# A change to a kernel

A Trainium2 kernel in Tile for eight cores. Each change is traced through the code before it is run; then its result is given, and at the end why.

## The inputs

From the reference program:

~~~python
kernel_name = 'mk_adaln_d1_jaxref_r4_6d898b'
~~~

The reference program's inputs, by name, type and shape, before any split over the cores:

~~~text
L0_attn_x: bfloat16 [2, 2048, 256]
L0_attn_qkv_w: bfloat16 [768, 256]
L0_attn_qkv_b: bfloat16 [768]
L0_attn_proj_w: bfloat16 [256, 256]
L0_attn_proj_b: bfloat16 [256]
L0_ffn_gate_w: bfloat16 [8, 256]
L0_ffn_gate_b: bfloat16 [8]
L0_ffn_expert_bias: bfloat16 [8]
L0_ffn_w1: bfloat16 [8, 256, 1024]
L0_ffn_b1: bfloat16 [8, 1024]
L0_ffn_w2: bfloat16 [8, 1024, 256]
L0_ffn_b2: bfloat16 [8, 256]
L0_c: bfloat16 [2, 256]
L0_wmod: bfloat16 [256, 1536]
~~~

## The kernel

This version passes the check below. Parts that the changes do not touch are left out, as marked.

~~~python
from collections import deque
from contextlib import ExitStack
import ml_dtypes
import numpy as np
import concourse.bass as bass
from concourse import mybir
F32 = mybir.dt.float32
BF16 = mybir.dt.bfloat16
F16 = mybir.dt.float16
I32 = mybir.dt.int32
U32 = mybir.dt.uint32
U16 = mybir.dt.uint16
ALU = mybir.AluOpType
ACT = mybir.ActivationFunctionType
AX = mybir.AxisListType
N = 2048
D = 256
H = 16
HD = 16
E = 8
DFF = 1024
NQ = 512
NB = 4
NSEL = 6
NG = E + 1
LMIN = 1e-30
ROWS = 80
OFF = 240.0
GAPMAX = 500.0
def input_shard_spec():
    return {"L0_attn_x": ("core_a", None, None), "L0_c": ("core_a", None)}
def _tables():
    pos = np.arange(N, dtype=np.float64)
    inv = 1.0 / 10000.0 ** (np.arange(0, HD, 2, dtype=np.float64) / HD)
    ang = pos[None, :] * np.repeat(inv, 2)[:, None]
    cos, sin = np.cos(ang), np.sin(ang)
    sgn = np.where(np.arange(HD) % 2 == 0, -1.0, 1.0)[:, None]
    t = np.stack([np.tile(cos, (8, 1)), np.tile(sgn * sin, (8, 1))], 1)
    return np.concatenate([t, t], 2).astype(np.float16)
def _consts():
    ident = np.eye(128, dtype=np.float32)
    swap = np.zeros((128, 128), np.float32)
# ... lines 43 to 46 left out
    for r in range(128):
# ... lines 48 to 51 left out
        m4[r, r // 32] = 1
    seg = (np.arange(128) % 16).astype(np.float32)[:, None]
    iota = np.tile(np.arange(8, dtype=np.float32), (128, 1))
    c16 = np.concatenate([ident, sel.reshape(128, 256), blk, m4], 1).astype(np.float16)
    cb = np.concatenate([ident, swap, bn, blk], 1).astype(ml_dtypes.bfloat16)
    slot = np.arange(128)[:, None] + 128 * np.arange(NG)[None, :]
    c32 = np.concatenate([ident, seg, iota, slot], 1).astype(np.float32)
    cl = np.concatenate([np.triu(np.ones((128, 128)), 1), np.ones((128, 128))], 1).astype(ml_dtypes.bfloat16)
    slots = np.tile(np.arange(128 * NG), (128, 1)).astype(np.float16)
    return c16, cb, c32, cl, slots
def kernel(tc, ins, outs):
    nc = tc.nc
    out = outs[0]
    x = ins["L0_attn_x"]
    qkv_w, qkv_b = ins["L0_attn_qkv_w"], ins["L0_attn_qkv_b"]
    proj_w, proj_b = ins["L0_attn_proj_w"], ins["L0_attn_proj_b"]
    gate_w, gate_b, ebias = ins["L0_ffn_gate_w"], ins["L0_ffn_gate_b"], ins["L0_ffn_expert_bias"]
    w1, b1, w2, b2 = ins["L0_ffn_w1"], ins["L0_ffn_b1"], ins["L0_ffn_w2"], ins["L0_ffn_b2"]
    c, wmod = ins["L0_c"], ins["L0_wmod"]
    tab_d = nc.inline_tensor(_tables(), name="ropetab")
    k16, kbf, k32, kl, ksl = _consts()
    c16_d = nc.inline_tensor(k16, name="const16")
    cb_d = nc.inline_tensor(kbf, name="constbf")
    c32_d = nc.inline_tensor(k32, name="const32")
    cl_d = nc.inline_tensor(kl, name="constl")
    slots_d = nc.inline_tensor(ksl, name="slots")
    ones_d = nc.inline_tensor(np.full((4, 4 * N), 64.0, np.float16), name="ones64")
    pid = nc.sync.partition_id()
    with ExitStack() as es:
        cp = es.enter_context(tc.sbuf_pool(name="const", bufs=1))
        wp = es.enter_context(tc.sbuf_pool(name="work", bufs=2))
        pp = es.enter_context(tc.sbuf_pool(name="probs", bufs=4))
        es2 = ExitStack()
        ep = es2.enter_context(tc.sbuf_pool(name="early", bufs=2))
        ps_o = es.enter_context(tc.psum_pool(name="ps_o", bufs=1))
        ps_m = es.enter_context(tc.psum_pool(name="ps_m", bufs=2))
        ps_a = es.enter_context(tc.psum_pool(name="ps_a", bufs=1))
        es_s = [ExitStack()]
        es.callback(lambda: es_s[0].close())
        ps_s = [es_s[0].enter_context(tc.psum_pool(name="ps_s", bufs=2))]
        turn = [0]
        def mm_tile(shape, dt=F32, name="mm"):
            if turn[0] is not None:
                turn[0] += 1
                if turn[0] % 3 == 0:
                    return ps_a.tile(shape, dt, name="acc", tag="acc")
            return ps_m.tile(shape, dt, name=name, tag="mm")
        def big_tile(shape, dt=F32):
            return ps_s[0].tile(shape, dt, name="S", tag="S")
        rows = []
        def to_rows(on):
            es_s[0].close()
            es_s[0] = ExitStack()
            rows.clear()
            if on:
                pool = es_s[0].enter_context(tc.psum_pool(name="ps_r", bufs=1))
                rows.append(pool.tile([128, 4, 2, 2, 128], F32, name="R"))
            else:
                ps_s[0] = es_s[0].enter_context(tc.psum_pool(name="ps_s2", bufs=2))
        xts = [(cp if i == 0 else ep).tile([128, 4, D], BF16, name="xt%d" % i, bufs=1) for i in range(4)]
        tab = ep.tile([128, 2, N], F16, name="tab", bufs=1)
        joff = (pid % 4) * 512
        def load_x(i):
            off = ((pid + i) % 4) * 512
            nc.sync.dma_start(out=xts[i][:],
                              in_=x[0, bass.ds(off, 512), :].rearrange("(t p) d -> p t d", p=128))
        def load_tab(i):
            nc.sync.dma_start(out=tab[:, :, 512 * i:512 * i + 512], in_=tab_d[:, :, bass.ds(joff + 512 * i, 512)])
        ct = cp.tile([128, 2], BF16, name="ct")
        nc.scalar.dma_start(out=ct[:], in_=c.rearrange("o (k p) -> p (o k)", p=128))
        load_x(0)
        wmA = ep.tile([128, 2, 512], BF16, name="wmA", bufs=1)
        nc.scalar.dma_start(out=wmA[:], in_=wmod[:, 0:512].rearrange("(k p) n -> p k n", p=128))
        cb = cp.tile([128, 520], BF16, name="cb")
        nc.scalar.dma_start(out=cb[:], in_=cb_d[:, :])
        c16 = cp.tile([128, 396], F16, name="c16")
        nc.scalar.dma_start(out=c16[:], in_=c16_d[:, :])
        qw = ep.tile([128, 6, D], BF16, name="qw", bufs=1)
# ... lines 130 to 132 left out
        qb = cp.tile([128, 6], BF16, name="qb")
# ... lines 134 to 142 left out
        c32 = cp.tile([128, 146], F32, name="c32")
        ident, segc, iota = c32[:, 0:128], c32[:, 128:129], c32[:, 129:137]
        slotc = c32[:, 137:146]
        cl = cp.tile([128, 256], BF16, name="cl")
        ltri, onesb = cl[:, 0:128], cl[:, 128:256]
        slots, xw, every, perms, xnb = [], [], [], [], []
        kk = cp.tile([128, 4, N], F16, name="kk")
        va = cp.tile([128, 16, H, 17], BF16, name="va")
        w1t = [cp.tile([128, 2, DFF], BF16, name="w1_%d" % e) for e in range(4)]
        w2t = [cp.tile([128, 8, D], BF16, name="w2_%d" % e) for e in range(4)]
        hz = cp.tile([128, 512], BF16, name="hz")
        phalf = cp.tile([128, 64], F32, name="phalf")
        sil = cp.tile([128, 2], F32, name="sil")
        th = cp.tile([128, 2], F32, name="th")
        sp = cp.tile([128, 2, 2], BF16, name="sp")
        def silu():
            nc.vector.tensor_scalar(out=th[:], in0=th[:], scalar1=1.0, scalar2=0.5, op0=ALU.add, op1=ALU.mult)
            nc.vector.tensor_mul(sil[:], th[:], ct[:])
            nc.vector.tensor_copy(sp[:, :, 0], sil[:])
            nc.vector.tensor_sub(sp[:, :, 1], sil[:], sp[:, :, 0])
        mcol = cp.tile([128, 4, 2], F32, name="mcol")
        def mod_cols(wm, base, at):
            mps = mm_tile([128, 2, 2, 2])
            for w in range(2):
                for oc in range(2):
                    for kc in range(2):
                        o = base + w * 256 + oc * 128
                        nc.tensor.matmul(mps[:, w, oc, :], lhsT=wm[:, kc, o:o + 128], rhs=sp[:, kc, :],
                                         start=(kc == 0), stop=(kc == 1))
            nc.vector.tensor_reduce(out=mcol[:, at:at + 2, :], in_=mps[:], axis=AX.X, op=ALU.add)
            nc.vector.tensor_scalar(out=mcol[:, at + 1, :], in0=mcol[:, at + 1, :], scalar1=1.0, scalar2=None, op0=ALU.add)
        sa, ca1, sb, cb1 = (mcol[:, i, :] for i in range(4))
        wqk = ep.tile([128, 2, 2, 2, 2, 128], F16, name="wqk", bufs=1)
        bqk = cp.tile([128, 2, 2, 2], F32, name="bqk")
        wv = ep.tile([128, 2, D], F16, name="wv", bufs=1)
        def prep_qk(w, hf):
            p_ = big_tile([128, 2, 256])
            for kc in range(2):
                nc.tensor.matmul(p_[:, kc, :], lhsT=qw[:, 2 * w + hf, kc * 128:(kc + 1) * 128], rhs=cb[:, 0:256],
                                 start=True, stop=True)
            nc.scalar.copy(out=wqk[:, :, w, hf], in_=p_[:].rearrange("p k (s f) -> p k s f", s=2))
        def prep_mm1():
            p_ = big_tile([128, 2, 2, 256])
            for w in range(2):
                for kc in range(2):
                    nc.tensor.matmul(p_[:, w, kc, :], lhsT=qw[:, 2 * w + 1, kc * 128:(kc + 1) * 128], rhs=cb[:, 0:256],
                                     start=True, stop=True)
            return p_
        def prep_copy1(p_):
            for w in range(2):
                nc.scalar.copy(out=wqk[:, :, w, 1], in_=p_[:, w].rearrange("p k (s f) -> p k s f", s=2))
        def prep_bias():
            bps = mm_tile([128, 2, 2, 2])
            for w in range(2):
                for hf in range(2):
                    for s in range(2):
                        nc.tensor.matmul(bps[:, w, hf, s:s + 1], lhsT=cb[:, s * 128:(s + 1) * 128],
                                         rhs=qb[:, 2 * w + hf: 2 * w + hf + 1], start=True, stop=True)
            nc.vector.tensor_copy(bqk[:], bps[:])
        def prep_v():
            p_ = big_tile([128, 2, 256], BF16)
            for kc in range(2):
                for rt in range(2):
                    nc.tensor.transpose(p_[:, kc, rt * 128:(rt + 1) * 128], qw[:, 4 + rt, kc * 128:(kc + 1) * 128], identb)
            nc.scalar.copy(out=wv[:], in_=p_[:])
        hT = ep.tile([128, 2, N], F16, name="hT", bufs=1)
        kpk = cp.tile([128, 2, N], F16, name="kpk")
        qpk = cp.tile([128, 2, NQ], F16, name="qpk")
        qq = cp.tile([128, NB, 4, 128], F16, name="qq")
        def ln_stats(src, n, tag):
            st = wp.tile([128, n, 6], F32, name=tag + "st")
            mv = wp.tile([128, n, 2], F32, name=tag + "mv")
            for t in range(n):
                nc.vector.bn_stats(out=st[:, t, :], in_=src[:, t, :])
            for t in range(n):
                nc.vector.bn_aggr(out=mv[:, t, :], in_=st[:, t, :])
            rs = wp.tile([128, n], F32, name=tag + "rs")
            nc.vector.tensor_scalar(out=rs[:], in0=mv[:, :, 1], scalar1=1e-5, scalar2=None, op0=ALU.add)
            nc.gpsimd.tensor_tensor(out=rs[:], in0=rs[:], in1=phalf[:, 32:32 + n], op=ALU.pow)
            return mv, rs
        lns = {}
        def do_stats(i):
            lns[i] = ln_stats(xts[i][:], 4, "a")
        def do_norm(i):
            mv, rs = lns[i]
            hn = ep.tile([128, 4, D], F16, name="hn")
            for t in range(4):
                nc.vector.tensor_scalar(out=hn[:, t, :], in0=xts[i][:, t, :], scalar1=mv[:, t, 0:1],
                                        scalar2=rs[:, t:t + 1], op0=ALU.subtract, op1=ALU.mult)
            lns[i] = []
            for kc in range(2):
                p_ = mm_tile([128, 512], F16)
                for t in range(4):
                    nc.tensor.transpose(p_[:, t * 128:(t + 1) * 128], hn[:, t, kc * 128:(kc + 1) * 128], ident16)
                lns[i].append(p_)
        def do_hT(i):
            for kc in range(2):
                nc.scalar.activation(out=hT[:, kc, 512 * i:512 * i + 512], in_=lns[i][kc][:], func=ACT.Identity,
                                     scale=ca1[:, kc:kc + 1], bias=sa[:, kc:kc + 1])
        ropes = {}
        def rope_mm(w, hf, i, big=True):
            raw = ep.tile([128, 2, 512], F16, name="raw", bufs=3)
            if big:
                p_ = big_tile([128, 2, 512])
                ps = [p_[:, s, :] for s in range(2)]
            else:
                ps = [mm_tile([128, 512])[:] for s in range(2)]
            for s in range(2):
# ... lines 251 to 255 left out
            ropes[w, hf, i] = raw
        def rope_rot(w, hf, i, dst, sq, e1=None, e2=None):
            raw = ropes[w, hf, i]
            (e1 or nc.vector).tensor_mul(sq, raw[:, 0, :], raw[:, 0, :])
            if e2 is not None:
                e2.tensor_mul(raw[:, 0, :], raw[:, 0, :], tab[:, 0, 512 * i:512 * i + 512])
                e2.tensor_mul(raw[:, 1, :], raw[:, 1, :], tab[:, 1, 512 * i:512 * i + 512])
            else:
                nc.vector.tensor_mul(raw[:], raw[:], tab[:, :, 512 * i:512 * i + 512])
            (e2 or nc.vector).tensor_add(dst, raw[:, 0, :], raw[:, 1, :])
        ksqs = {}
        def k_rot(i, hf, e1=None):
            cols = slice(512 * i, 512 * i + 512)
            ksqs[i] = ep.tile([128, 512], BF16, name="ksq")
            rope_rot(1, hf, i, kpk[:, hf, cols], ksqs[i][:], e1)
            for gg in range(2):
                for j in range(4):
                    nc.sync.dma_start(out=kk[32 * j:32 * j + 16, 2 * hf + gg, cols],
                                      in_=kpk[64 * gg + 16 * j:64 * gg + 16 * j + 16, hf, cols])
        def k_norm(i, nps):
            ksv = ksqs[i][:].rearrange("p (i s) -> p s i", s=16)
            for s in range(16):
                nc.tensor.matmul(nps[:, 32 * i:32 * i + 32], lhsT=bnb[:, 128 - s:256 - s], rhs=ksv[:, s, :],
                                 start=(s == 0), stop=(s == 15))
        def do_q(hf):
            rope_mm(0, hf, 0)
            rope_rot(0, hf, 0, qpk[:, hf, :], qsq[:, hf, :])
        qsq = cp.tile([128, 2, NQ], BF16, name="qsq")
        def do_v(i):
            p_ = big_tile([128, 4, 256])
            for t in range(4):
                kt = 4 * i + t
                for kc in range(2):
                    nc.tensor.matmul(p_[:, t, :], lhsT=hT[:, kc, kt * 128:(kt + 1) * 128], rhs=wv[:, kc, :],
                                     start=(kc == 0), stop=(kc == 1))
            nc.scalar.copy(out=va[:, 4 * i:4 * i + 4, :, 0:16], in_=p_[:].rearrange("p t (h d) -> p t h d", h=H))
        kbds = [cp.tile([128, 8, 16 * NSEL], F16, name="kbd%d" % hf) for hf in range(2)]
        t2s = [cp.tile([128, 8], F32, name="t2_%d" % hf) for hf in range(2)]
        def sel_keys(hf, nps):
            top = wp.tile([128, 8], F32, name="top")
            tix = wp.tile([128, 8], U32, name="tix")
            nc.vector.max_with_indices(top[:], tix[:], nps[:])
            gix = wp.tile([128, NSEL], U16, name="gix")
            nc.vector.tensor_scalar(out=gix[:], in0=tix[:, 0:NSEL], scalar1=16.0, scalar2=segc, op0=ALU.mult, op1=ALU.add)
            ksel = wp.tile([128, 16 * NSEL], F16, name="ksel")
            rest = wp.tile([128, 1], F32, name="rest")
# ... lines 302 to 306 left out
            tcol = wp.tile([128, 128], F32, name="tcol")
# ... lines 308 to 316 left out
        def spread_q(qbd, g, src):
            nc.vector.tensor_mul(qbd[:, g], src.unsqueeze(1).to_broadcast([128, 4, 128]),
                                 m4.unsqueeze(2).to_broadcast([128, 4, 128]))
        qbds = {0: wp.tile([128, 4, 4, 128], F16, name="qbd")}
        def next_q(b):
            qbds[b] = wp.tile([128, 4, 4, 128], F16, name="qbd")
            for g in range(4):
                spread_q(qbds[b], g, qq[:, b, g, :])
                yield
        def shift_rows(hf, b0, nb):
            q_ = mm_tile([128, nb, 8])
            for t in range(nb):
                nc.tensor.matmul(q_[:, t, :], lhsT=qsq[:, hf, (b0 + t) * 128:(b0 + t + 1) * 128], rhs=blkb,
                                 start=True, stop=True)
            z = zall[:, b0:b0 + nb, 8 * hf:8 * hf + 8]
            qn = wp.tile([128, nb, 8], F32, name="qn%d" % nb)
            qf = qn[:].rearrange("p t h -> p (t h)")
            nc.vector.tensor_scalar(out=qn[:], in0=q_[:], scalar1=1e-6, scalar2=None, op0=ALU.add)
            if hf == 0 and nb == 1:
                nc.gpsimd.tensor_tensor(out=qf, in0=qf, in1=phalf[:, 0:8 * nb], op=ALU.pow)
            else:
                y = wp.tile([128, 8 * nb], F32, name="ny%d" % nb)
                t_ = wp.tile([128, 8 * nb], F32, name="nt%d" % nb)
                nc.vector.tensor_scalar(out=t_[:].bitcast(I32), in0=qf.bitcast(I32), scalar1=1, scalar2=None,
                                        op0=ALU.arith_shift_right)
                nc.vector.tensor_scalar(out=y[:].bitcast(I32), in0=t_[:].bitcast(I32), scalar1=-1.0,
                                        scalar2=float(0x5F3759DF), op0=ALU.mult, op1=ALU.add)
                for _ in range(2):
                    nc.vector.tensor_mul(t_[:], y[:], y[:])
                    nc.vector.scalar_tensor_tensor(out=t_[:], in0=t_[:], scalar=-0.5, in1=qf, op0=ALU.mult, op1=ALU.mult)
                    nc.vector.scalar_tensor_tensor(out=y[:], in0=t_[:], scalar=1.5, in1=y[:], op0=ALU.add, op1=ALU.mult)
                nc.vector.tensor_mul(qf, qf, y[:])
            yield
            nc.vector.tensor_mul(z, qn[:], t2s[hf][:].unsqueeze(1).to_broadcast([128, nb, 8]))
            yield
            smax = sall[:, b0:b0 + nb, 8 * hf:8 * hf + 8]
            for t in range(nb):
                b = b0 + t
                for u in range(2):
                    hs = slice(4 * u, 4 * u + 4)
                    s_ = mm_tile([128, 4, 16 * NSEL])
                    nc.tensor.matmul(s_[:], lhsT=qpk[:, hf, b * 128:(b + 1) * 128], rhs=kbds[hf][:, hs, :],
                                     start=True, stop=True)
                    nc.vector.tensor_reduce(out=smax[:, t, hs], in_=s_[:], axis=AX.X, op=ALU.max)
                    if b == 0 and hf == 0 and u == 0:
                        heat(2)
                    nc.vector.scalar_tensor_tensor(out=z[:, t, hs], in0=z[:, t, hs], scalar=1.02, in1=smax[:, t, hs],
                                                   op0=ALU.mult, op1=ALU.max)
                    nc.vector.tensor_scalar(out=zsp[:, b, 2 * hf + u, 16:128:32], in0=z[:, t, hs], scalar1=-1.0 / 64,
                                            scalar2=OFF / 64, op0=ALU.mult, op1=ALU.add)
                    p_ = mm_tile([128, 128])
                    nc.tensor.matmul(p_[:], lhsT=sel16[:, u, :], rhs=qpk[:, hf, b * 128:(b + 1) * 128],
                                     start=True, stop=False)
                    nc.tensor.matmul(p_[:], lhsT=zsp[:, b, 2 * hf + u, :], rhs=ident16, start=False, stop=True)
                    if b == 0:
                        spread_q(qbds[0], 2 * hf + u, p_[:])
                    else:
                        nc.vector.tensor_copy(qq[:, b, 2 * hf + u, :], p_[:])
                    yield
        zall = cp.tile([128, NB, H], F32, name="zall")
        sall = cp.tile([128, NB, H], F32, name="sall")
        zsp = cp.tile([128, NB, 4, 128], F16, name="zsp")
        def heat(n, p_=None):
            p_ = mm_tile([128, 512], name="heat")[:] if p_ is None else p_[:, 0, :]
            for _ in range(n):
                nc.tensor.matmul(p_, lhsT=hz[:, 0:128], rhs=hz[:], start=True, stop=True)
        def shifts(hf, nps, g2):
            for _ in sel_keys(hf, nps):
                yield
            yield from g2
        n0 = ps_o.tile([128, 128], F32, name="po", tag="po")
        with tc.manual_schedule(engines={mybir.EngineType.DVE, mybir.EngineType.Activation, mybir.EngineType.PE,
                                         mybir.EngineType.Pool}):
            nc.vector.memset(hz[:], 0.0)
            nc.vector.memset(phalf[:, 0:32], 0.5)
            nc.vector.memset(phalf[:, 32:64], -0.5)
            for g in range(4):
                (nc.gpsimd if g < 2 else nc.vector).memset(kk[:, g, :], 0.0)
            nc.gpsimd.memset(zsp[:], 0.0)
            nc.scalar.activation(out=th[:], in_=ct[:], func=ACT.Tanh, scale=0.5)
            heat(12)
            do_stats(0)
# ... lines 399 to 405 left out
            do_stats(1)
            nc.gpsimd.dma_start(out=kk[16:128:32, :, :], in_=ones_d[:, :].rearrange("h (g n) -> h g n", g=4))
            prep_bias()
            prep_v()
# ... lines 410 to 452 left out
            wmB = cp.tile([128, 2, 1024], BF16, name="wmB")
            nc.gpsimd.dma_start(out=wmB[:], in_=wmod[:, 512:1536].rearrange("(k p) n -> p k n", p=128))
            pw = cp.tile([128, 2, D], BF16, name="pw")
            nc.gpsimd.dma_start(out=pw[:], in_=proj_w.rearrange("(t p) d -> p t d", p=128))
            pb = cp.tile([128, D], BF16, name="pb")
            nc.gpsimd.dma_start(out=pb[:], in_=proj_b[:].unsqueeze(0).to_broadcast([128, D]))
            gw = cp.tile([8, D], BF16, name="gw")
            nc.gpsimd.dma_start(out=gw[:], in_=gate_w[:, :])
            gb8 = cp.tile([128, 2, 8], BF16, name="gb8")
            nc.gpsimd.dma_start(out=gb8[:, 0, :], in_=gate_b[:].unsqueeze(0).to_broadcast([128, 8]))
            nc.gpsimd.dma_start(out=gb8[:, 1, :], in_=ebias[:].unsqueeze(0).to_broadcast([128, 8]))
            b1r = cp.tile([64, 128], BF16, name="b1r")
            nc.gpsimd.dma_start(out=b1r[:], in_=b1.rearrange("e (f p) -> (e f) p", p=128))
            b2s = cp.tile([8, D], BF16, name="b2s")
# ... lines 467 to 474 left out
            spb = wp.tile([128, 2, 2, 128], BF16, name="spb", bufs=1)
            nc.vector.tensor_copy(spb[:], sp[:].unsqueeze(3).to_broadcast([128, 2, 2, 128]))
            bvb = wp.tile([128, 2, 128], F16, name="bvb", bufs=1)
            nc.vector.tensor_copy(bvb[:], qb[:, 4:6].unsqueeze(2).to_broadcast([128, 2, 128]))
        def more_keys():
            for i in range(2, 4):
                rope_mm(1, 1, i, False)
                yield
                k_rot(i, 1)
                k_norm(i, n1)
                yield
            es2.close()
            lp = es.enter_context(tc.sbuf_pool(name="late", bufs=1))
            w1t.extend(lp.tile([128, 2, DFF], BF16, name="w1_%d" % e) for e in range(4, E))
            w2t.extend(lp.tile([128, 8, D], BF16, name="w2_%d" % e) for e in range(4, E))
            xw.append(lp.tile([128, 2, DFF], BF16, name="xw1"))
            xw.append(lp.tile([128, 8, D], BF16, name="xw2"))
            every.append(lp.tile([128, 8, 2 * D + 2], BF16, name="every"))
            slots.append(lp.tile([128, 128 * NG], F16, name="slots"))
            perms.extend(lp.tile([128, 128 * (NG if b % 2 else E)], F16, name="perm%d" % b) for b in range(NB))
            xnb.extend(lp.tile([128, D], F16, name="xnb%d" % b) for b in range(NB))
        last_exp = [None]
        def qk_exp(b, g, k2):
            if rows:
                R = rows[0][:, :, k2 % 2]
                for t in range(2):
                    kt = 2 * k2 + t
                    for j in range(4):
                        nc.tensor.matmul(R[:, j, t, :], lhsT=kk[32 * j:32 * j + 32, g, kt * 128:(kt + 1) * 128],
                                         rhs=qq[32 * j:32 * j + 32, b, g, :], start=True, stop=True)
                P = pp.tile([128, 2, 4, 128], BF16, name="P")
                nc.scalar.activation(out=P[:].rearrange("p t j q -> p j t q"), in_=R, func=ACT.Exp, scale=0.25)
                return P
            S = big_tile([128, 2, 4, 128])
            for t in range(2):
                kt = 2 * k2 + t
                nc.tensor.matmul(S[:, t, :, :], lhsT=kk[:, g, kt * 128:(kt + 1) * 128], rhs=qbds[b][:, g],
                                 start=True, stop=True)
            P = pp.tile([128, 2, 4, 128], BF16, name="P")
            last_exp[0] = nc.scalar.activation(out=P[:], in_=S[:], func=ACT.Exp, scale=0.25)
            return P
        def pv(po, P, b, g, k2):
            for t in range(2):
                kt = 2 * k2 + t
                for j in range(4):
                    h = 4 * g + j
                    nc.tensor.matmul(po[:, h, :], lhsT=P[:, t, j, :], rhs=va[:, kt, h, :],
                                     start=(h == 0 and kt == 0), stop=(h == H - 1 and kt == 15), skip_group_check=True)
        gab = cp.tile([128, 2, D], F32, name="gab")
        ga, gb = gab[:, 0, :], gab[:, 1, :]
        wpj = cp.tile([128, 2, D], F16, name="wpj")
        gpb = cp.tile([128, D], F32, name="gpb")
        gwT = cp.tile([128, 2, 8], F32, name="gwT")
        gbias = cp.tile([128, 8], F32, name="gbias")
        ngsum = cp.tile([128, 8], F32, name="ngsum")
        b1T = cp.tile([128, 64], F32, name="b1T")
        b1b = cp.tile([128, 64], BF16, name="b1b")
        nb1 = cp.tile([128, 64], F32, name="nb1")
        cfull = cp.tile([8, D], F16, name="cfull")
        chalf = cp.tile([8, D], F16, name="chalf")
        def gate_row(w, o):
            gps = mm_tile([128, D])
            for i, (kc, hl) in enumerate(((0, 0), (0, 1), (1, 0), (1, 1))):
                nc.tensor.matmul(gps[:], lhsT=spb[:, kc, hl, :], rhs=wmB[:, kc, o:o + 256], start=(i == 0), stop=(i == 3))
            sg = wp.tile([128, D], F32, name="sg", bufs=1)
            nc.vector.tensor_scalar(out=sg[:], in0=gps[:], scalar1=0.0, scalar2=-0.5, op0=ALU.is_ge, op1=ALU.add)
            nc.vector.scalar_tensor_tensor(out=gab[:, w, :], in0=sg[:], scalar=4.0, in1=gps[:], op0=ALU.mult, op1=ALU.mult)
            yield
            nc.vector.scalar_tensor_tensor(out=gab[:, w, :], in0=gab[:, w, :], scalar=0.5, in1=sg[:],
                                           op0=ALU.max, op1=ALU.mult)
            yield
        def late_consts():
            mod_cols(wmB, 256, 2)
            yield from gate_row(0, 0)
            for kc in range(2):
                p_ = mm_tile([128, 256], BF16)
# ... lines 551 to 565 left out
            sbb = wp.tile([128, 2, 128], F32, name="sbb", bufs=1)
            nc.vector.tensor_copy(sbb[:], sb[:].unsqueeze(2).to_broadcast([128, 2, 128]))
            none = wp.tile([128, 128], F32, name="none", bufs=1)
# ... lines 569 to 571 left out
                nc.tensor.matmul(p_[:, 0, :], lhsT=sbb[:, kc, :], rhs=gwT[:, kc, :], start=(kc == 0), stop=(kc == 1))
            nc.vector.tensor_add(gbias[:], gbias[:], p_[:, 0, :])
            nc.vector.tensor_mul(gwT[:], gwT[:], cb1[:].unsqueeze(2).to_broadcast([128, 2, 8]))
            for kc in range(2):
                nc.tensor.matmul(p_[:, 1, :], lhsT=none[:], rhs=gwT[:, kc, :], start=(kc == 0), stop=(kc == 1))
            nc.vector.tensor_copy(ngsum[:], p_[:, 1, :])
            yield
        def ffn_consts():
            yield from gate_row(1, 768)
            p_ = mm_tile([128, 64], BF16)
            nc.tensor.transpose(p_[:], b1r[:], identb[0:64, 0:64])
            nc.vector.tensor_copy(b1T[:], p_[:])
            nc.vector.tensor_scalar(out=nb1[:], in0=b1T[:], scalar1=-1.0, scalar2=None, op0=ALU.mult)
            nc.vector.tensor_copy(b1b[:], p_[:])
            yield
            p_ = mm_tile([128, 2, 2, 8])
            for e in range(E):
                for k in range(2):
                    for a in range(2):
                        for f in range(4):
                            i = 4 * a + f
                            nc.tensor.matmul(p_[:, k, a, e:e + 1], lhsT=w2t[e][:, i, 128 * k:128 * k + 128],
                                             rhs=b1b[:, 8 * e + i:8 * e + i + 1], start=(f == 0), stop=(f == 3))
                    yield
            ch = wp.tile([128, 2, 2, 8], F32, name="ch", bufs=1)
            nc.vector.tensor_copy(ch[:], p_[:])
            nc.vector.tensor_add(ch[:, :, 1, :], ch[:, :, 0, :], ch[:, :, 1, :])
            t_ = mm_tile([8, 2, 2, 128])
            for a in range(2):
                for k in range(2):
                    nc.tensor.transpose(t_[:, a, k, :], ch[:, k, a, :], ident)
            for dst, a in ((chalf, 0), (cfull, 1)):
                cs = wp.tile([8, D], F32, name="cs")
                nc.vector.tensor_add(cs[:], t_[:, a].rearrange("p k d -> p (k d)"), b2s[:])
                nc.vector.tensor_mul(dst[:], cs[:], gab[0:8, 1, :])
            yield
        state = [dict() for _ in range(NB)]
        masks = [cp.tile([128, 8], BF16, name="mask%d" % b) for b in range(NB)]
        mTs = [cp.tile([8, 128], F16, name="mT%d" % b) for b in range(NB)]
        keyrow = [cp.tile([128, 2, 128], F16, name="keyrow%d" % p) for p in range(NB // 2)]
        xnb1 = cp.tile([128, 8], F32, name="xnb1")
        xb1 = cp.tile([128, 8], F32, name="xb1")
        def post(b, po):
            st = state[b]
            l = wp.tile([128, H], F32, name="l")
            nc.vector.tensor_scalar(out=l[:], in0=po[:, :, 16], scalar1=LMIN, scalar2=None, op0=ALU.max)
            nc.vector.reciprocal(l[:], l[:])
            o_sb = wp.tile([128, H, 16], F16, name="o_sb")
            nc.vector.tensor_mul(o_sb[:], po[:, :, 0:16], l[:].unsqueeze(2).to_broadcast([128, H, 16]))
            xpb = wp.tile([128, D], F32, name="xpb", bufs=1)
            nc.gpsimd.tensor_add(xpb[:], xts[0][:, b, :], gpb[:])
# ... lines 623 to 627 left out
            oT = wp.tile([128, 2, 128], F16, name="oT")
# ... lines 629 to 633 left out
            x1 = wp.tile([128, 1, D], F32, name="x1", bufs=4)
# ... lines 635 to 641 left out
            xT = wp.tile([128, 2, 128], F32, name="xT", bufs=1)
            if b == NB - 1:
                nc.scalar.copy(out=xT[:], in_=p_[:])
            else:
                nc.vector.tensor_copy(xT[:], p_[:])
            yield
# ... lines 648 to 650 left out
            lg = wp.tile([128, 8], F32, name="lg")
            nc.vector.scalar_tensor_tensor(out=lg[:], in0=ngsum[:], scalar=mv[:, 0, 0:1], in1=l_[:], op0=ALU.mult, op1=ALU.add)
            nc.vector.scalar_tensor_tensor(out=lg[:], in0=lg[:], scalar=rs[:, 0:1], in1=gbias[:], op0=ALU.mult, op1=ALU.add)
            mx = wp.tile([128, 8], F32, name="mx")
            ix = wp.tile([128, 8], U32, name="ix")
            nc.vector.max_with_indices(mx[:], ix[:], lg[:])
            ixf = wp.tile([128, 1], F32, name="ixf")
            nc.vector.tensor_copy(ixf[:], ix[:, 0:1])
            mask = masks[b]
            nc.vector.tensor_scalar(out=mask[:], in0=iota, scalar1=ixf[:, 0:1], scalar2=None, op0=ALU.is_equal)
            odd = b % 2
            r_ = mm_tile([128, 8])
            nc.tensor.matmul(r_[:], lhsT=ltri, rhs=mask[:], start=True, stop=not odd)
            if odd:
                nc.tensor.matmul(r_[:], lhsT=onesb, rhs=masks[b - 1][:], start=False, stop=True)
            nc.vector.tensor_scalar(out=xnb[b][:], in0=x1[:, 0, :], scalar1=mv[:, 0, 0:1], scalar2=rs[:, 0:1],
                                    op0=ALU.subtract, op1=ALU.mult)
            yield
            rm = wp.tile([128, 8], F32, name="rm")
            nc.vector.tensor_mul(rm[:], r_[:], mask[:])
            r = wp.tile([128, 1], F32, name="r")
            nc.vector.tensor_reduce(out=r[:], in_=rm[:], axis=AX.X, op=ALU.add)
            key = wp.tile([128, 1], F32, name="key")
            nc.vector.scalar_tensor_tensor(out=key[:], in0=ixf[:], scalar=128.0, in1=r[:], op0=ALU.mult, op1=ALU.add)
            if odd:
                more = wp.tile([128, 1], F32, name="more")
                nc.vector.tensor_scalar(out=more[:], in0=r[:], scalar1=128.0, scalar2=None, op0=ALU.is_ge)
                jump = wp.tile([128, 1], F32, name="jump")
                nc.vector.tensor_scalar(out=jump[:], in0=ixf[:], scalar1=-128.0, scalar2=128.0 * (E - 1),
# ... lines 680 to 682 left out
            kb = wp.tile([128, 128], F16, name="kb")
            nc.vector.tensor_copy(kb[:], key[:].to_broadcast([128, 128]))
            nc.vector.tensor_scalar(out=perms[b][:, 0:384], in0=slots[0][:, 0:384], scalar1=key[:, 0:1], scalar2=None,
                                    op0=ALU.is_equal)
            yield
            kb_ = mm_tile([128, 128])
            nc.tensor.matmul(kb_[:], lhsT=kb[:], rhs=ident16, start=True, stop=True)
            nc.vector.tensor_copy(keyrow[b // 2][:, odd, :], kb_[:])
            m_ = mm_tile([8, 128], BF16)
            nc.tensor.transpose(m_[:], mask[:], identb)
            nc.vector.tensor_copy(mTs[b][:], m_[:])
            nc.vector.tensor_scalar(out=perms[b][:, 384:perms[b].shape[1]], in0=slots[0][:, 384:perms[b].shape[1]], scalar1=key[:, 0:1], scalar2=None,
                                    op0=ALU.is_equal)
            st["perm"] = True
            yield
            if odd:
                om = wp.tile([128, 8], BF16, name="om")
                nc.vector.tensor_scalar(out=om[:], in0=mask[:], scalar1=more[:, 0:1], scalar2=None, op0=ALU.mult)
                o_ = mm_tile([128, 8])
                nc.tensor.matmul(o_[:], lhsT=onesb, rhs=om[:], start=True, stop=True)
                oh = wp.tile([128, 8], F32, name="oh")
                nc.vector.tensor_scalar(out=oh[:], in0=o_[:], scalar1=0.0, scalar2=None, op0=ALU.is_gt)
                oi = wp.tile([1, 8], F32, name="oi")
                nc.vector.tensor_mul(oi[:], oh[0:1, :], iota[0:1, :])
                ei = wp.tile([1, 1], I32, name="ei")
                nc.vector.tensor_reduce(out=ei[:], in_=oi[:], axis=AX.X, op=ALU.max)
                if b == NB - 1 and not spill:
                    oa = wp.tile([1, 1], I32, name="oa", bufs=1)
                    nc.vector.tensor_reduce(out=oa[:], in_=oh[0:1, :], axis=AX.X, op=ALU.max)
                    spill.append(nc.values_load(oa[:], engines={mybir.EngineType.PE, mybir.EngineType.DVE,
                                                                mybir.EngineType.Activation}, min_val=0, max_val=1))
                ev = nc.values_load(ei[:], engines={mybir.EngineType.SP}, min_val=0, max_val=E - 1)
                nc.sync.dma_start(out=xw[0][:], in_=w1[bass.ds(ev, 1)].rearrange("o (k p) f -> p (o k) f", p=128))
                nc.sync.dma_start(out=xw[1][:], in_=w2[bass.ds(ev, 1)].rearrange("o (k p) f -> p (o k) f", p=128))
                bx = wp.tile([128, 8, 8], F32, name="bx", bufs=1)
                nc.vector.tensor_mul(bx[:], nb1[:].rearrange("p (e i) -> p i e", e=E),
                                     oh[:].unsqueeze(1).to_broadcast([128, 8, 8]))
                nc.vector.tensor_reduce(out=xnb1[:], in_=bx[:], axis=AX.X, op=ALU.add)
                nc.vector.tensor_scalar(out=xb1[:], in0=xnb1[:], scalar1=-1.0, scalar2=None, op0=ALU.mult)
                yield
        flag, drained, spill = [], [], []
        def ffn(p, redo=False):
            blocks = (2 * p, 2 * p + 1)
            last = p == NB // 2 - 1
            turn[0] = None
            accs = []
            hgs, pts, h1s, ys = {}, {}, {}, {}
            def gather(g):
                p_ = mm_tile([128, 2, 128])
                use = blocks if g < E else blocks[1:]
                for kc in range(2):
                    for b in use:
                        nc.tensor.matmul(p_[:, kc, :], lhsT=xnb[b][:, kc * 128:(kc + 1) * 128],
                                         rhs=perms[b][:, 128 * g:128 * g + 128], start=(b == use[0]), stop=(b == use[-1]))
                hgs[g] = wp.tile([128, 2, 128], BF16, name="hg")
# ... lines 738 to 744 left out
                pts[g] = wp.tile([128, 2, 128], F16, name="pt", bufs=4)
                nc.vector.tensor_scalar(out=pts[g][:], in0=keyrow[p][:], scalar1=slotc[:, g:g + 1], scalar2=None,
                                        op0=ALU.is_equal)
            def scatter(g):
                y, pt = ys.pop(g), pts.pop(g)
                if g == order[0]:
                    accs.append(ps_a.tile([128, 2, D], F32, name="acc", tag="acc"))
# ... lines 752 to 760 left out
            def up(g):
                w, nb, pb_ = (w1t[g], nb1[:, 8 * g:8 * g + 8], b1T[:, 8 * g:8 * g + 8]) if g < E else (xw[0], xnb1[:], xb1[:])
                if last:
                    h1 = pp.tile([128, 2, 4, 128], BF16, name="P")[:].rearrange("p a f n -> p (a f) n")
                else:
                    h1 = wp.tile([128, 8, 128], BF16, name="h1", bufs=2)[:]
# ... lines 767 to 785 left out
            def down(g):
                w = w2t[g] if g < E else xw[1]
                h1 = h1s.pop(g)
                p_ = mm_tile([128, 256])
                for f in range(8):
                    nc.tensor.matmul(p_[:], lhsT=h1[:, f, :], rhs=w[:, f, :], start=(f == 0), stop=(f == 7))
                    if f == 3:
                        yield
                ys[g] = wp.tile([128, D], F16, name="ysb")
                nc.vector.tensor_mul(ys[g][:], p_[:], gb)
                yield
            skip = last and not redo
            order = [0, 1, 2, 3, 4, 5, 6, 7] if skip else [0, 1, 2, 3, 4, E, 5, 6, 7]
            ng = len(order)
            gather(order[0])
            yield
            for n in range(ng + 1):
                if n == 5 and last and not redo:
                    flag.append(any_flag())
                if n < ng:
                    if n + 1 < ng:
                        gather(order[n + 1])
                    yield from up(order[n])
                else:
                    state[blocks[0]]["up"] = True
                if n > 1:
                    scatter(order[n - 2])
                if n > 0:
                    yield from down(order[n - 1])
            scatter(order[-1])
            if skip:
                with tc.If(spill[0] != 0, preferred_fallthrough_block=False):
                    gather(E)
                    for _ in up(E):
# ... lines 820 to 823 left out
            acc = accs[0]
            w = 2 * D + (0 if last or redo else 2)
            res = wp.tile([128, 2 * D + 2], BF16, name="res", bufs=1)
            if w > 2 * D:
                gap = wp.tile([128, NB, H], F32, name="gap", bufs=1)
                nc.gpsimd.tensor_sub(gap[:], zall[:], sall[:])
                gmax = wp.tile([128, 1], F32, name="gmax", bufs=1)
                nc.vector.tensor_reduce(out=gmax[:], in_=gap[:], axis=AX.XY, op=ALU.max)
                nc.vector.tensor_scalar(out=res[:, 2 * D:w], in0=gmax[:].to_broadcast([128, 2]), scalar1=GAPMAX,
                                        scalar2=None, op0=ALU.is_gt)
            for h, b in enumerate(blocks):
                nc.vector.tensor_add(res[:, D * h:D * h + D], acc[:, h, :], state[b]["x1"][:, 0, :])
            yield
            parts = [(0, D), (D, w)] if last else [(0, w)]
            eas = [every[0][:, :, lo:hi] for lo, hi in parts]
            with tc.collective(replica_groups=[list(range(8))], shared_outs=eas, sems=len(parts)) as cc:
                for ea, (lo, hi), recv in zip(eas, parts, cc.sems):
                    cc.remote_dma_broadcast_einops(ea, res[:, lo:hi], remote_sem=recv, repeat="R p f -> S p R f")
                for ea, recv in zip(eas, cc.sems):
                    cc.wait_inc(recv, 16, acquire=[ea])
            ov = out.rearrange("a (r q p) d -> q p (a r) d", r=4, q=NB, p=128)
            for h, b in enumerate(blocks):
                for hf in range(2):
                    (nc.scalar if hf and last else nc.sync).dma_start(
                        out=ov[b, :, 4 * hf:4 * hf + 4, :], in_=every[0][:, 4 * hf:4 * hf + 4, D * h:D * h + D])
            yield
        def any_flag():
            fl = wp.tile([128, 1], F32, name="fl", bufs=1)
            nc.vector.tensor_reduce(out=fl[:], in_=every[0][:, :, 2 * D:2 * D + 1], axis=AX.XY, op=ALU.max)
            f_ = mm_tile([1, 128])
            nc.tensor.transpose(f_[:], fl[:], ident)
            fm = wp.tile([1, 1], F32, name="fm", bufs=1)
            nc.vector.tensor_reduce(out=fm[:], in_=f_[:], axis=AX.X, op=ALU.max)
            fi = wp.tile([1, 1], I32, name="fi", bufs=1)
            nc.vector.tensor_copy(fi[:], fm[:])
            return nc.values_load(fi[:], min_val=0, max_val=1)
        def exact_rows(b):
            qbds[b] = wp.tile([128, 4, 4, 128], F16, name="qbd")
            for g in range(4):
                hf, u = g // 2, g % 2
                for ex in range(2):
                    p_ = mm_tile([128, 128])
                    nc.tensor.matmul(p_[:], lhsT=sel16[:, u, :], rhs=qpk[:, hf, b * 128:(b + 1) * 128],
                                     start=True, stop=not ex)
                    if ex:
                        nc.tensor.matmul(p_[:], lhsT=zsp[:, b, g, :], rhs=ident16, start=False, stop=True)
                    spread_q(qbds[b], g, p_[:])
                    if ex:
                        break
                    mrow = wp.tile([128, 4, 4], F32, name="mrow")
                    for j in range(4):
                        for kc in range(4):
                            s_ = mm_tile([128, 512])
                            nc.tensor.matmul(s_[:], lhsT=qbds[b][:, g, j, :], rhs=kk[:, g, 512 * kc:512 * kc + 512],
                                             start=True, stop=True)
                            nc.vector.tensor_reduce(out=mrow[:, j, kc:kc + 1], in_=s_[:], axis=AX.X, op=ALU.max)
                    mmax = wp.tile([128, 4], F32, name="mmax")
                    nc.vector.tensor_reduce(out=mmax[:], in_=mrow[:], axis=AX.X, op=ALU.max)
                    nc.vector.tensor_scalar(out=zsp[:, b, g, 16:128:32], in0=mmax[:], scalar1=-1.0 / 64, scalar2=None,
                                            op0=ALU.mult)
        fast, slow = deque(), deque()
        def step(q):
            while q and (q is fast or ready()):
                try:
                    next(q[0])
                    return
                except StopIteration:
                    q.popleft()
                    if q is slow:
                        slow_b.popleft()
        slow_b = deque()
        def ready():
            b = slow_b[0]
            return b < 0 or "perm" in state[b]
        def setup_fill():
            yield from more_keys()
            g2 = shift_rows(1, 0, 1)
            sk = sel_keys(1, n1)
            with tc.high_priority():
                next(sk)
                next(sk)
            yield
            next(g2)
            yield
            lc = late_consts()
            for _ in range(4):
                yield next(lc)
            with tc.high_priority():
                next(sk)
            yield
            yield from g2
            yield from block_q(1)
            yield from lc
        def block_q(b):
            yield from shift_rows(0, b, 1)
            yield from shift_rows(1, b, 1)
            if b < NB - 1:
                yield from next_q(b)
        fast.append(setup_fill())
        units = [(b, g, k2) for b in range(NB) for g in range(4) for k2 in range(8)]
        wloads = deque((e, w) for w in (1, 0) for e in range(E))
        pend = deque()
        pos = {}
        def finish_unit():
            P, u = pend.popleft()
            b, g, k2 = u
            if (g, k2) == (0, 0):
                pos[b] = ps_o.tile([128, H, 17], F32, name="po", tag="po")
            pv(pos[b], P, *u)
            if (g, k2) == (3, 7):
                fast.append(post(b, pos[b]))
                if b % 2:
                    slow.append(ffn(b // 2))
                    slow_b.append(b)
        for i, u in enumerate(units):
            if u[1:] == (1, 2) and 0 < u[0] < NB - 1:
                fast.append(block_q(u[0] + 1))
            if i == ROWS:
                to_rows(True)
            P = qk_exp(*u)
            if i % 2 == 1 and wloads:
                e, w = wloads.popleft()
                dst = (w2t if w else w1t)[e]
                dma = nc.sync.dma_start(out=dst[:], in_=(w2 if w else w1)[e].rearrange("(k p) f -> p k f", p=128))
                tc.add_manual_dep(dma.ins, last_exp[0].ins.name,
                                  mybir.DependencyInfo(mybir.DependencyClass.Sync, mybir.DependencyReason.DATA), reason="pace")
            if i == 20:
                nc.sync.dma_start(out=slots[0][:], in_=slots_d[:, :])
            if i == 42:
                slow.append(ffn_consts())
                slow_b.append(-1)
            pend.append((P, u))
            if len(pend) > 2:
                finish_unit()
                step(fast)
                if u[0] == 0:
                    step(fast)
                if slow and ready() and (i < 64 or 8 * i % 15 < 8):
                    step(slow)
        to_rows(False)
        drained.append(True)
        while pend:
            step(slow)
            finish_unit()
        first, second = slow
        def more(q):
            return next(q, StopIteration) is not StopIteration
        while fast:
            with tc.high_priority():
                step(fast)
            for n in range(2):
                if "up" not in state[0]:
                    more(first)
                if not n:
                    heat(1, big_tile([128, 2, 512]))
        while "up" not in state[0]:
            more(first)
        going = True
        while more(second):
            going = going and more(first)
        with tc.If(flag[0] != 0, preferred_fallthrough_block=False):
            for b in range(NB):
                exact_rows(b)
                po = ps_o.tile([128, H, 17], F32, name="po", tag="po")
                for g in range(4):
                    for k2 in range(8):
                        pv(po, qk_exp(b, g, k2), b, g, k2)
                for _ in post(b, po):
                    pass
                if b % 2:
                    for _ in ffn(b // 2, True):
                        pass
~~~

## The check

Each version is built for the chip and then run in the instruction-level simulator with its race detector on. The run must end, and the outputs must be finite and agree with the reference within bounds. A version can fail by a data race, a semaphore race, a deadlock, NaN or inf, wrong values, a read of memory that it has not written, or a refusal by the build. The simulator fills memory that was never written with NaN and refuses most reads of bytes that still belong to an earlier tile. Tile gives a tile its slot at its first write; tiles of one tag take their slots in the order in which the code first writes them, while other ready work may be reordered; a deadlock over slots is found when the kernel is built. The race detector takes semaphore waits and drains, with what follows from them, as order. Queue order serves between TensorE's matmuls and transposes, except in the row-tile case below; on another engine it does not order a compute instruction's write after an earlier compute instruction's read, whatever the distance. It also counts as data races, when nothing orders them, two engines on one PSUM bank and 32-partition quadrant, reads included; two matmuls from different row tiles of one tiling mode into one bank and quadrant; and two Pool instructions in which different Q7 cores both read or both write the same 16 partitions, the cores being counted from each operand's start partition. A wait on an engine's compute instruction covers its earlier compute instructions. Most reads of SBUF or PSUM bytes last written under another tensor's name are refused, padding included.

## Change 1, to the kernel above

~~~diff
--- before.py
+++ after.py
@@ -98,6 +98,7 @@
             return ps_m.tile(shape, dt, name=name, tag="mm")
         def big_tile(shape, dt=F32):
             return ps_s[0].tile(shape, dt, name="S", tag="S")
+        row_exps = []
         rows = []
         def to_rows(on):
             es_s[0].close()
@@ -500,10 +501,16 @@
                 for t in range(2):
                     kt = 2 * k2 + t
                     for j in range(4):
-                        nc.tensor.matmul(R[:, j, t, :], lhsT=kk[32 * j:32 * j + 32, g, kt * 128:(kt + 1) * 128],
-                                         rhs=qq[32 * j:32 * j + 32, b, g, :], start=True, stop=True)
+                        mm = nc.tensor.matmul(R[:, j, t, :], lhsT=kk[32 * j:32 * j + 32, g, kt * 128:(kt + 1) * 128],
+                                              rhs=qq[32 * j:32 * j + 32, b, g, :], start=True, stop=True)
+                        if row_exps:
+                            tc.declare_no_dep(mm.ins, row_exps[-1].ins, reason="disjoint columns")
+                        if len(row_exps) > 1:
+                            tc.add_manual_dep(mm.ins, row_exps[-2].ins.name, mybir.DependencyInfo(
+                                mybir.DependencyClass.Sync, mybir.DependencyReason.DATA), reason="half read")
                 P = pp.tile([128, 2, 4, 128], BF16, name="P")
-                nc.scalar.activation(out=P[:].rearrange("p t j q -> p j t q"), in_=R, func=ACT.Exp, scale=0.25)
+                row_exps.append(None)
+                row_exps[-1] = nc.scalar.activation(out=P[:].rearrange("p t j q -> p j t q"), in_=R, func=ACT.Exp, scale=0.25)
                 return P
             S = big_tile([128, 2, 4, 128])
             for t in range(2):
~~~

### Trace

1. The diff, hunk by hunk.
 - `row_exps = []` is a new Python list beside `rows`. It touches no memory, tag or semaphore.
 - In the `if rows:` branch of `qk_exp`, each of the eight matmuls into `R[:, j, t, :]` is kept as `mm`. If `row_exps` is not empty, `tc.declare_no_dep(mm.ins, row_exps[-1].ins, ...)` is called. If it holds more than one entry, `tc.add_manual_dep(mm.ins, row_exps[-2]...)` adds a Sync edge.
 - The activation is stored by `row_exps.append(None)` and then `row_exps[-1] = nc.scalar.activation(...)`. Operands, shapes and tags (`R`, `P`) are unchanged.

2. The list handling. During the matmul loop of a row unit, no `None` is in the list yet, because the append comes after the loop. On the first row unit, i=80, the list is empty and neither call is made. On i=81, `row_exps[-1]` is exp(80) and the length is 1, so only the removal is made. On i=82, `[-1]` is exp(81) and `[-2]` is exp(80). After the append, `row_exps[-1] =` overwrites the `None` with the real instruction. Does any call meet `None.ins`? No: each `None` is replaced before `qk_exp` returns.

3. The geometry of R. `pool.tile([128, 4, 2, 2, 128], F32, name="R")` holds 4*2*2*128*4 = 8192 bytes per partition, which is four banks. The step of the first free axis, j, is 2*2*128*4 = 2048 bytes, so head row j has bank j of the tile to itself. The next axis, `k2 % 2`, has a step of 1024 bytes: both halves of a row lie in the same bank. Axis t has a step of 512 bytes.
 - Unit with k2 even: for each j, the matmuls write bytes 0..1023 of bank j.
 - Unit with k2 odd: for each j, they write bytes 1024..2047 of bank j.
 - The exp reads `R = rows[0][:, :, k2 % 2]`, all 128 partitions, one half of each of the four banks.
 So the halves are "disjoint columns", as the reason string says, but not disjoint banks. Every matmul writes 128 output partitions, that is all four quadrants.

4. Row tiles against each other. The matmuls for j = 0..3 take `kk[32 * j:32 * j + 32, ...]`, four different row tiles, and write banks 0..3 respectively. One row tile always meets its own bank, with t=0 and t=1 and both halves included. No two row tiles share a bank, so the TensorE-to-TensorE side stays clean. `start=True` clears written bits over the whole bank; nothing accumulates here and data is not cleared, so the other half's data survives. That closes the write-to-write question.

5. Same-half reuse. Unit 82 (b=2, g=2, k2=2) writes half 0, which exp(80) reads. The added edge is on `row_exps[-2]` = exp(80), with class Sync, so the matmul waits for that read. At unit 81 the half is 1, untouched before in this tile. At i=127, k2=7, half 1, the edge goes to exp(125), which read half 1. Parity stays consistent because each g has eight units. The byte overlap is ordered.

6. Other-half access: matmul(i) against exp(i-1). Take i=81. Matmul(81) with j=0, t=0 writes bank 0, bytes 1024..1535, in quadrants 0-3. Exp(80) on ScalarE reads bank 0, bytes 0..1023, in the same quadrants. In the earlier version this pair was held apart by the dependency that Tile draws for two engines on one bank of a tensor. The new line `tc.declare_no_dep(mm.ins, row_exps[-1].ins, reason="disjoint columns")` names exactly this pair and withdraws it for all eight matmuls of the unit. Does something else order them?

7. Candidates for another order on PE at i=81.
 - The manual edge: not made at i=81. At i=82 it goes to exp(80), one unit too old to cover exp(81).
 - The `pv` matmuls: `pend` holds two units before unit i is appended. After unit 80 is appended, `finish_unit()` pops unit 78, so the last `pv` traced before qk(81) reads P of unit 78 and waits for exp(78) at most. For a middle trip, i=100, the last `pv` is of unit 97, waiting for exp(97); the manual edge waits for exp(98). Exp(99) is not covered.
 - P slots: `pp` has four buffers, and the P tile is written by the activation, not by the matmul. It holds back ScalarE only.
 - Operands: `kk` and `qq` are written long before, and not by exp(i-1). `qq[:, b, ...]` is written by VectorE copies.
 - Steps between units: `step(fast)` and `step(slow)` can put PE work between that waits for ScalarE or VectorE work. Some such step could on some trips wait for a ScalarE instruction queued behind exp(i-1), covering it. Slow steps run only when `8 * i % 15 < 8`, and fast steps run `post` or `block_q` pieces, or nothing once the queue is empty. At i=82, 8*82 % 15 = 656 % 15 = 11, so no slow step follows unit 82. What remains before qk(83) is `pv` of unit 80, a possible fast step, and the manual edge to exp(81). None of the printed lines there asks for exp(82). The bodies of `post` and `ffn` are partly left out, but an accidental wait would be needed on every one of 47 trips.

8. Timing. Exp(i-1) becomes ready when matmul(i-1) has finished, and it reads 1024 elements per partition; by the Trainium skill's ScalarE activation page, an ACTIVATE costs about 0.83 ns per element plus a fixed part, so over a microsecond. With exp(i-2) done, PE can start qk(i) while exp(i-1) is streaming out of banks 0..3. That overlap is what the new edges are written to obtain.

9. What the overlap means. The Trainium skill's PSUM page says that two engines on the same bank and 32-partition quadrant collide even at disjoint columns of the bank, reads included, and that the hardware raises an error instead of arbitrating. The check counts the same pair as a data race. The bytes being disjoint does not close the question; bank and quadrant are the same for every j.

10. Remaining places. Entering rows: at i=80 the R tile takes over the banks of the closed `ps_s` pool, and no removal is declared there because the list is empty. Leaving: `to_rows(False)` clears `rows`, and later `qk_exp` calls in the redo take the `big_tile` branch and never look at `row_exps`. The Sync edges all run from an older exp to a later matmul, so they make no cycle. `last_exp` is untouched. Space does not change, and the added edges name only existing instructions.

11. Weighing. The list handling, same-half order, row tiles and pool hand-over hold. The fault is the withdrawn order between matmul(i) and exp(i-1) on banks shared by the two halves, met from i=81 on, before any output is compared. The doubt left is whether `declare_no_dep` really drops the bank edge, which its use here indicates. The forecast is a data race: a TensorE write against a ScalarE read in one PSUM bank and quadrant.

Verdict before the run: it fails with a data race (chance of passing: 5 in 100).

### Result

The version failed with a data race.

~~~text
concourse.bass_interp.WorkerRaceCondition: Worker process crashed during simulation: 1 (exit code 1), 2 (exit code 1), 3 (exit code 1), 4 (exit code 1), 5 (exit code 1), 6 (exit code 1), 7 (exit code 1), 8 (exit code 1)
Worker 1 raised bass_rust.PsumBankConflict: PSUM bank conflict (core 0): Activation READ(R_2545) and the earlier PE WRITE(R_2545) both use PSUM bank 4, partitions 0-31, and nothing orders them: the earlier instruction is PE instruction #2698 and engine Activation is only synchronized with PE instructions through #2688. Two engines may not access one 2048-byte PSUM bank within the same 32-partition quadrant at the same time, reads included and whether or not their bytes overlap (here partitions 0-127 on PE and 0-127 on Activation): the bank is one single-ported RAM per partition and the hardwar [cut]
Prior Instruction I-2577 :  PE Matmult out=[dt.float32@R_2545_set+384:[[2048, 128], [1, 128]]] in=[dt.float16@qq_169_set+1280:[[2048, 32], [1, 128]], dt.float16@kk_147_set+4480:[[8192, 32], [1, 128]]] start_tensor_calc=True stop_tensor_calc=True tile_size=(32, 128) tile_position=(0, 0) ldweights=False  layer=timed_kernel
Current Instruction I-2555 : ACT Activation wait:S[PE_88]>=1353 out=[dt.bfloat16@P_2554_set:[[1024, 128], [128, 4], [512, 2], [1, 128]]] in=[dt.float32@R_2545_set:[[2048, 128], [512, 4], [1, 256]], 0, 0.25, 0] func=ActivationFunctionType.Exp  update:S[Activation_88]++1 layer=timed_kernel
Prior Instruction Traceback:
File "kernel.py", line 950, in kernel
P = qk_exp(*u)
File "kernel.py", line 504, in qk_exp
mm = nc.tensor.ma
~~~

## Trying a fix

Step 6 found this. Activation I-2555 reads half 0 of R_2545 for unit 80; PE I-2577 writes +384, that is j=0, half 1, t=1, of unit 81. Both use bank 4. PE instruction #2698 lies beyond #2688, the last one synchronized. The `declare_no_dep` line removed the order.

~~~diff
--- before.py
+++ after.py
@@ -499,17 +499,18 @@
             if rows:
                 R = rows[0][:, :, k2 % 2]
-                for t in range(2):
-                    kt = 2 * k2 + t
-                    for j in range(4):
-                        mm = nc.tensor.matmul(R[:, j, t, :], lhsT=kk[32 * j:32 * j + 32, g, kt * 128:(kt + 1) * 128],
-                                              rhs=qq[32 * j:32 * j + 32, b, g, :], start=True, stop=True)
-                        if row_exps:
-                            tc.declare_no_dep(mm.ins, row_exps[-1].ins, reason="disjoint columns")
-                        if len(row_exps) > 1:
-                            tc.add_manual_dep(mm.ins, row_exps[-2].ins.name, mybir.DependencyInfo(
-                                mybir.DependencyClass.Sync, mybir.DependencyReason.DATA), reason="half read")
                 P = pp.tile([128, 2, 4, 128], BF16, name="P")
-                row_exps.append(None)
-                row_exps[-1] = nc.scalar.activation(out=P[:].rearrange("p t j q -> p j t q"), in_=R, func=ACT.Exp, scale=0.25)
+                for c2 in range(2):
+                    for t in range(2):
+                        kt = 2 * k2 + t
+                        for j in range(2 * c2, 2 * c2 + 2):
+                            mm = nc.tensor.matmul(R[:, j, t, :], lhsT=kk[32 * j:32 * j + 32, g, kt * 128:(kt + 1) * 128],
+                                                  rhs=qq[32 * j:32 * j + 32, b, g, :], start=True, stop=True)
+                            if len(row_exps) > 1:
+                                tc.add_manual_dep(mm.ins, row_exps[-2].ins.name, mybir.DependencyInfo(
+                                    mybir.DependencyClass.Sync, mybir.DependencyReason.DATA), reason="half read")
+                    row_exps.append(None)
+                    row_exps[-1] = nc.scalar.activation(
+                        out=P[:, :, 2 * c2:2 * c2 + 2, :].rearrange("p t j q -> p j t q"),
+                        in_=R[:, 2 * c2:2 * c2 + 2, :, :], func=ACT.Exp, scale=0.25)
                 return P
             S = big_tile([128, 2, 4, 128])
~~~

Each exp now reads two whole banks' rows. `row_exps[-2]` is the previous unit's exp of the same bank pair, so every matmul waits for it, while `row_exps[-1]` touches the other two banks and may overlap. Row tiles keep their own banks and space is unchanged. The new risks are the sliced four-axis patterns and two partial writes of `P`, which `pv` reads; both look ordinary. Chance of passing: 88 in 100.

The patched version passed the check.

The run confirms that the split order passes; no chip ran it. The patch cures the fault and keeps a possible overlap between bank pairs, but gives up `declare_no_dep` and any overlap inside a pair. No run tested the manual edges alone. Two forecast claims are false: `in_=R[:, 2 * c2:2 * c2 + 2, :, :]` covers 1024 of 2048 bytes in each bank, and at i=80 `if len(row_exps) > 1:` adds no edge.

## Why change 1 failed

The rule is in the message and in the Trainium skill's PSUM page: two engines on one bank and quadrant conflict even at disjoint columns, reads included. In the passing kernel, Tile's bank-level dependency within the tensor ordered the pair.

A chip would go wrong too where the two accesses meet in time (not run): the page gives an error status and mostly wrong data for the colliding reader.

The trace in hindsight. The forecast was right, by the real cause. Step 6 decided it, naming matmul(81) against exp(80), the two units in the message; step 3 supplied the shared bank and step 9 the rule. Step 7 rested partly on the left-out bodies of `post` and `ffn`, and marked that. The failing run settles its question for i=81, where nothing else orders the pair, and step 11's doubt whether `declare_no_dep` really drops the bank edge. The patched version does not make that call and passes.

To carry over. When a change withdraws a dependency because two engines use disjoint columns of a PSUM tile, work out from the byte strides whether those columns share a 2048-byte bank and a quadrant. If they do, the order is still required.
